# A change to a kernel

A Trainium2 kernel in raw Bass. Each change is traced through the code before it is run; then its result is given, and at the end why.

## The inputs

The reference program's inputs, by name, type and shape:

~~~text
x: float32 [32, 64, 256]
ctx_2048: float32 [32, 64, 256]
mask_BxS2_ik0: int32 [32, 64]
L0_xattn_q_w: float32 [256, 256]
L0_xattn_q_b: float32 [256]
L0_xattn_kv_w: float32 [256, 512]
L0_xattn_kv_b: float32 [512]
L0_xattn_out_w: float32 [256, 256]
L0_xattn_out_b: float32 [256]
L0_xattn_postnorm_w: float32 [256]
L0_xattn_mlp_w1: float32 [256, 1024]
L0_xattn_mlp_b1: float32 [1024]
L0_xattn_mlp_w2: float32 [1024, 256]
L0_xattn_mlp_b2: float32 [256]
L1_xattn_ln1_w: float32 [256]
L1_xattn_ln1_b: float32 [256]
L1_xattn_ln2_w: float32 [256]
L1_xattn_ln2_b: float32 [256]
L1_xattn_maa_x: float32 [256]
L1_xattn_maa_w: float32 [256]
L1_xattn_maa_k: float32 [256]
L1_xattn_maa_v: float32 [256]
L1_xattn_maa_r: float32 [256]
L1_xattn_maa_g: float32 [256]
L1_xattn_maa_w1: float32 [256, 160]
L1_xattn_maa_w2: float32 [5, 32, 256]
L1_xattn_time_decay: float32 [256]
L1_xattn_decay_w1: float32 [256, 64]
L1_xattn_decay_w2: float32 [64, 256]
L1_xattn_faaaa: float32 [32, 8, 1]
L1_xattn_Wr: float32 [256, 256]
L1_xattn_Wk: float32 [256, 256]
L1_xattn_Wv: float32 [256, 256]
L1_xattn_Wg: float32 [256, 256]
L1_xattn_Wo: float32 [256, 256]
L1_xattn_gn_w: float32 [256]
L1_xattn_gn_b: float32 [256]
L1_xattn_fmaa_k: float32 [256]
L1_xattn_fmaa_r: float32 [256]
L1_xattn_fWk: float32 [256, 256]
L1_xattn_fWr: float32 [256, 256]
L1_xattn_fWv: float32 [256, 256]
~~~

## The kernel

This version passes the check below. Parts that the changes do not touch are left out, as marked.

~~~python
from contextlib import ExitStack
import numpy as np
import concourse.bass as bass
from concourse import mybir
B, L, C = 32, 64, 256
KEYS = 2 * L
NH0, DH = 16, 16
NH1, S = 32, 8
F = 4 * C
MAA = 5
DM, DD = 32, 64
P = 128
H = C // P
GB = 4
T = GB * L
TT = T // P
GROUPS = B // GB
R = 4
NS = (GB // 2) * R
FC = F // P
EPS0, EPS1 = 1e-6, 1e-5
MASKED = -1e30
BANK_USES = [
# ... lines 24 to 32 left out
BANK_OF = {use: (b, k, len(uses)) for b, uses in enumerate(BANK_USES) for k, use in enumerate(uses)}
MIX_ORDER = (2, 1, 3, 0, 4)
SETUP = 7
def build(nc, io):
    f32, f32r = mybir.dt.float32, mybir.dt.float32r
    bf16, i32 = mybir.dt.bfloat16, mybir.dt.int32
    ALU, ACT, AX = mybir.AluOpType, mybir.ActivationFunctionType, mybir.AxisListType
    mult, add, sub, amax = ALU.mult, ALU.add, ALU.subtract, ALU.max
    with ExitStack() as ctx:
        def sb(name, shape, dt=f32):
            return ctx.enter_context(nc.sbuf_tensor(name, shape, dt))
        def seqs_of_halves(t):
            return t[:, :, :].rearrange("p h (b l) -> p h b l", l=L)
        def sem(name):
            return ctx.enter_context(nc.semaphore(name))
# ... lines 48 to 85 left out
        v_z = sb("v_z", [P, GB, H * R, 4, DH])
        nmax = sb("nmax", [P, NS, 4])
        den = sb("den", [P, NS, 4])
        rden = sb("rden", [P, NS, 4])
        prob = sb("prob", [P, 4, 4, KEYS])
        prob_T = sb("prob_T", [P, GB // 2, R, 4, P])
# ... lines 92 to 117 left out
        NR = 3
        state = sb("state", [P, NR, H * T])
        rs = sb("rs", [P, NR, H * T])
# ... lines 121 to 128 left out
        bank = [ctx.enter_context(nc.psum_tensor(f"bank{b}", [P, 512], f32)) for b in range(8)]
        bank_full = [sem(f"bank_full{b}") for b in range(8)]
        bank_free = [sem(f"bank_free{b}") for b in range(8)]
        def psum(use):
            return bank[BANK_OF[use][0]]
        def first(g):
            return isinstance(g, int) and g == 0
        def full(eng, use, g):
            b, k, n = BANK_OF[use]
            eng.wait_ge(bank_full[b], g * n + (k + 1))
        def room(eng, use, g):
            b, k, n = BANK_OF[use]
            if not first(g) or k:
                eng.wait_ge(bank_free[b], g * n + k)
        def taken(eng, use, g):
            b, k, n = BANK_OF[use]
            eng.wait_ge(bank_free[b], g * n + (k + 1))
        def filled(ins, use):
            ins.then_inc(bank_full[BANK_OF[use][0]], 1)
        def freed(ins, use):
            ins.then_inc(bank_free[BANK_OF[use][0]], 1)
# ... lines 150 to 163 left out
        s0_done, state_done, rs_done = sem("s0_done"), sem("state_done"), sem("rs_done")
# ... lines 165 to 167 left out
        def seqs(ap):
            return ap.rearrange("p (a l) -> p a l", l=L)
# ... lines 170 to 172 left out
        SMALL = [(b1, "b1"), (rows, "rows"), (cols, "cols"), (parity, "parity")]
# ... lines 174 to 180 left out
            def load_h(g):
                if not first(g):
                    full(sp, "v1", g - 1)
                sp.dma_start(h_T[:, :, :, :], io["h_T"][bass.ds(g, 1), :, :].rearrange(
                    "g p (h b k) -> p (g h) b k", h=H, b=GB)).then_inc(h_in, 16)
            def load_mask(g):
                if not first(g):
                    sp.wait_ge(mask_done, g)
                sp.dma_start(mask_i[:, :, :], io["mask"][:, bass.ds(g * GB, GB), :].broadcast_to([P, GB, L])).then_inc(mask_in, 16)
            def load_x(g):
                if not first(g):
                    taken(sp, "out", g - 1)
                sp.dma_start(x_tok[:, :, :], io["x"][bass.ds(g * T, T), :].rearrange(
                    "(t p) c -> p t c", p=P)).then_inc(x_in, 16)
            def store(g):
                sp.wait_ge(o_done, g + 1)
                sp.dma_start(io["out"][bass.ds(g * T, T), :].rearrange("(t p) c -> p t c", p=P),
                             o[:, :, :]).then_inc(out_done, 16)
# ... lines 199 to 217 left out
        def _(pe):
            mm = nc.tensor.matmul
            def project_T(use, w, x, g):
                room(pe, use, g)
                for m in range(H):
                    for k in range(H):
                        last = mm(psum(use)[:, m * T:(m + 1) * T], w[:, k, m * P:(m + 1) * P], x[:, k, :],
                                  start=k == 0, stop=k == H - 1)
                filled(last, use)
            def project_tok(use, x, w, g):
                room(pe, use, g)
                for t in range(TT):
                    for k in range(H):
                        last = mm(psum(use)[:, t * C:(t + 1) * C], x[:, k, t * P:(t + 1) * P], w[:, k, :],
                                  start=k == 0, stop=k == H - 1)
                filled(last, use)
            def turn(use, x, g):
                room(pe, use, g)
                for t in range(TT):
                    for h in range(H):
                        last = nc.tensor.transpose(psum(use)[:, h * T + t * P:h * T + (t + 1) * P],
                                                   x[:, t, h * P:(h + 1) * P], ident[:, :])
                filled(last, use)
            def q_proj(g):
                pe.wait_ge(h_in, g * 16 + 16)
                room(pe, "q", g)
                for m in range(H):
                    for k in range(H):
                        last = mm(psum("q")[:, m * T:(m + 1) * T], q_w[:, k, m * P:(m + 1) * P],
                                  h_T[:, k, :, L:KEYS], start=k == 0, stop=k == H - 1)
                filled(last, "q")
            def k_proj(m, g):
                room(pe, f"k{m}", g)
                for k in range(H):
                    last = mm(psum(f"k{m}")[:, :], k_w[:, k, m * P:(m + 1) * P], h_T[:, k, :, :],
                              start=k == 0, stop=k == H - 1)
                filled(last, f"k{m}")
            def v_proj(n, g):
                room(pe, f"v{n}", g)
                for j in range(2):
                    for k in range(H):
                        last = mm(psum(f"v{n}")[:, j * C:(j + 1) * C], h_T[:, k, 2 * n + j, :], v_w[:, k, :],
                                  start=k == 0, stop=k == H - 1)
                filled(last, f"v{n}")
            def scores(n, g):
                bp, r = n // R, n % R
                if n == 0:
                    taken(pe, "q", g)
                    taken(pe, "k0", g)
                    taken(pe, "k1", g)
                    pe.wait_ge(mask_done, g + 1)
                room(pe, f"s{n}", g)
                out = psum(f"s{n}")
                for j in range(4):
                    b, h = 2 * bp + j // 2, j % 2
                    mm(out[:, j * P:(j + 1) * P], q_T[32 * r:32 * r + 32, h, b, :, :],
                       k_T[32 * r:32 * r + 32, h, b, :], start=j == 0, stop=False, skip_group_check=True)
                filled(mm(out[:, :], ones[32 * r:32 * r + 1, :], mask[32 * r:32 * r + 1, 2 * bp:2 * bp + 2, :]
                          .unsqueeze(2).broadcast_to([1, 2, H, KEYS]), start=False, stop=True,
                          skip_group_check=True), f"s{n}")
            def turn_probs(n, g):
                pe.wait_ge(prob_done, g * NS + n + 1)
                room(pe, f"p{n}", g)
                for j in range(4):
                    last = nc.tensor.transpose(psum(f"p{n}")[:, j * P:(j + 1) * P], prob[:, n % 4, j, :], ident[:, :])
                filled(last, f"p{n}")
            def attend(bp, g):
                taken(pe, f"p{R * bp + 2}", g)
                taken(pe, f"p{R * bp + 3}", g)
                if bp:
                    taken(pe, "v1", g)
                room(pe, f"o{bp}", g)
                for j in range(4):
                    b, h = 2 * bp + j // 2, j % 2
                    c = h * P + (j // 2) * L
                    for par in range(2):
                        for r in range(R):
                            last = mm(psum(f"o{bp}")[32 * r:32 * r + 32, c:c + L],
                                      v_z[:, b, h * R + r, 2 * par:2 * par + 2, :],
                                      prob_T[:, bp, r, j, par * L:(par + 1) * L], start=par == 0, stop=par == 1)
                filled(last, f"o{bp}")
            def out_proj(g):
                taken(pe, "o1", g)
                project_tok("out", att_T, out_w, g)
            def turn_norm(g):
                pe.wait_ge(nrm_done, g + 1)
                turn("norm", nrm, g)
            def mlp_up(n, g):
                if n == 0:
                    taken(pe, "norm", g)
                room(pe, f"m{n}", g)
                for j in range(2):
                    c = (2 * n + j) * P
                    for k in range(H):
                        last = mm(psum(f"m{n}")[:, j * T:(j + 1) * T], w1[:, k, c:c + P], n_T[:, k, :],
                                  start=k == 0, stop=k == H - 1)
                filled(last, f"m{n}")
            def mlp_down(t, g):
                if t == 0:
                    room(pe, "mlp", g)
                for k in range(FC):
                    if t == 0 and k % 2 == 0:
                        taken(pe, f"m{k // 2}", g)
                    last = mm(psum("mlp")[:, t * C:(t + 1) * C], hid[:, k, t * P:(t + 1) * P], w2[:, k, :],
                              start=k == 0, stop=k == FC - 1)
                if t == TT - 1:
                    filled(last, "mlp")
            def turn_xa(g):
                pe.wait_ge(xh_done[0], g + 1)
                turn("xa", xh, g)
            def maa(g):
                pe.wait_ge(xx_done, g + 1)
                room(pe, "maa", g)
                for k in range(H):
                    mm(psum("maa")[:, 0:T], maa_w1[:, k, 0:P], xx[:, k, :], start=k == 0, stop=k == H - 1)
                for k in range(H):
                    last = mm(psum("maa")[0:DM, T:2 * T], maa_w1[:, k, P:P + DM], xx[:, k, :],
                              start=k == 0, stop=k == H - 1)
                filled(last, "maa")
            def mix(f, g):
                if f == MIX_ORDER[0]:
                    taken(pe, "maa", g)
                room(pe, f"mix{f}", g)
                for h in range(H):
                    if f < 4:
                        w, x = maa_w2[32 * f:32 * f + 32, h * P:(h + 1) * P], th[32 * f:32 * f + 32, :]
                    else:
                        w, x = maa_w2g[:, h * P:(h + 1) * P], thg[:, :]
                    last = mm(psum(f"mix{f}")[:, h * T:(h + 1) * T], w, x, start=True, stop=True)
                filled(last, f"mix{f}")
            def decay1(g):
                pe.wait_ge(mixed_done, g * MAA + MIX_ORDER.index(0) + 1)
                room(pe, "decay1", g)
                for k in range(H):
                    last = mm(psum("decay1")[0:DD, 0:T], decay_w1[:, k, :], mixed[:, 0, k, :],
                              start=k == 0, stop=k == H - 1)
                filled(last, "decay1")
            def decay2(g):
                taken(pe, "decay1", g)
                room(pe, "decay2", g)
                for h in range(H):
                    last = mm(psum("decay2")[:, h * T:(h + 1) * T], decay_w2[:, h * P:(h + 1) * P], d1[:, :],
                              start=True, stop=True)
                filled(last, "decay2")
            def proj(use, f, w, g):
                pe.wait_ge(mixed_done, g * MAA + MIX_ORDER.index(f) + 1)
                project_T(use, w, mixed[:, f, :, :], g)
            def v_centred(g):
                taken(pe, "v", g)
                room(pe, "vc", g)
                mm(psum("vc")[:, :], centre[:, :], v_hi[:, :], start=True, stop=False)
                filled(mm(psum("vc")[:, :], centre[:, :], v_lo[:, :], start=False, stop=True), "vc")
            def bonus_sum(g):
                pe.wait_ge(ruk_done, g + 1)
                room(pe, "bonus", g)
                filled(mm(psum("bonus")[:, :], block[:, :], ruk[:, :, :], start=True, stop=True), "bonus")
            def v_rep(t, g):
                room(pe, f"vr{t}", g)
                mm(psum(f"vr{t}")[:, :], rep[:, t, :], v_hi[:, :], start=True, stop=False)
                filled(mm(psum(f"vr{t}")[:, :], rep[:, t, :], v_lo[:, :], start=False, stop=True), f"vr{t}")
            def y_sum(t, g):
                pe.wait_ge(rs_done, g * S + t + 1)
                if t == 0:
                    room(pe, "y", g)
                last = mm(psum("y")[:, :], fold[:, t, :], rs[:, t % NR, :], start=t == 0, stop=t == S - 1)
                if t == S - 1:
                    filled(last, "y")
            def variance(g):
                pe.wait_ge(sq_done, g + 1)
                room(pe, "var", g)
                n = P // S
                for t in range(TT):
                    for h in range(H):
                        c = (t * H + h) * n
                        last = mm(psum("var")[:, c:c + n], sq[:, h, t * P:(t + 1) * P], mean16[:, :],
                                  start=True, stop=True)
                filled(last, "var")
            def turn_rstd(g):
                pe.wait_ge(gwide_done, g + 1)
                room(pe, "rstd", g)
                for t in range(TT):
                    for h in range(H):
                        last = nc.tensor.transpose(psum("rstd")[:, h * T + t * P:h * T + (t + 1) * P],
                                                   g_wide[:, t, h * P:(h + 1) * P], ident[:, :])
                filled(last, "rstd")
            def w_out(g):
                pe.wait_ge(z_done, g + 1)
                project_tok("wo", z, wo, g)
            def turn_xc(g):
                pe.wait_ge(xh_done[1], g + 1)
                turn("xc", xh2, g)
            def ffn_key(g):
                pe.wait_ge(xkr_done, g + 1)
                project_T("fk", fwk, xk2, g)
            def ffn_value(g):
                pe.wait_ge(kk_done, g + 1)
                project_tok("fv", kk, fwv, g)
            def both(g0, g1, g2):
                a, b, c = (g is not None for g in (g0, g1, g2))
                if a: q_proj(g0); k_proj(0, g0); v_proj(0, g0); k_proj(1, g0)
                if b: turn_xa(g1)
                if a: v_proj(1, g0)
                if b: maa(g1)
                for n in range(NS + 3):
                    if a and n < NS: scores(n, g0)
                    if c and n == 0: w_out(g2)
                    if b and n == 3: proj("k", 1, wk, g1)
                    if b and n == 4: proj("r", 3, wr, g1)
                    if b and n < MAA: mix(MIX_ORDER[n], g1)
                    if b and n == 2: proj("v", 2, wv, g1)
                    if c and n == 2: turn_xc(g2)
                    if b and n == 5: decay1(g1)
                    if c and n == 5: ffn_key(g2)
                    if a and n >= 3: turn_probs(n - 3, g0)
                    if b and n == 6: decay2(g1); proj("g", 4, wg, g1)
                    if c and n == 6: project_tok("fr", xr2, fwr, g2)
                    if b and n == 7: v_centred(g1)
                    if c and n == 7: ffn_value(g2)
                    if a and n == R + 3: attend(0, g0)
                    if b and n == 8: bonus_sum(g1); v_rep(0, g1)
                    if b and n == 9: v_rep(1, g1); v_rep(2, g1)
                    if b and n == 10: y_sum(0, g1); v_rep(3, g1)
                if a: attend(1, g0)
                if b: y_sum(1, g1); v_rep(4, g1)
                if a: out_proj(g0)
                for t in range(2, S):
                    if b:
                        y_sum(t, g1)
                        if t + 3 < S: v_rep(t + 3, g1)
                    if a and t == 3: turn_norm(g0)
                    if a and 4 <= t < 7: mlp_up(t - 4, g0)
                    if a and t == 6: mlp_up(3, g0)
                if a: mlp_down(0, g0)
                if b: variance(g1)
                if a: mlp_down(1, g0)
                if b: turn_rstd(g1)
            pe.wait_ge(l0_w, 16 * (len(L0_LOADS) + len(L0_LATER)))
            pe.wait_ge(setup, SETUP)
            both(0, None, None)
            pe.wait_ge(l1_w, 16 * len(L1_LOADS))
            pe.wait_ge(l1_const, 2)
            both(1, 0, None)
            with pe.Fori(2, GROUPS) as i:
                both(i, i - 1, i - 2)
            both(None, GROUPS - 1, GROUPS - 2)
            both(None, None, GROUPS - 1)
        @blk.scalar
        def _(act):
            fn = nc.scalar.activation
            def q_out(g):
                full(act, "q", g)
                for h in range(H):
                    for par in range(2):
                        last = fn(q_T[:, h, :, par, :], seqs(psum("q")[:, h * T:(h + 1) * T]), ACT.Identity,
                                  bias=q_bias[:, h, par:par + 1], scale=parity[:, par:par + 1])
                freed(last, "q")
            def k_out(m, g):
                full(act, f"k{m}", g)
                freed(fn(k_T[:, m, :, :], psum(f"k{m}")[:, :].rearrange("p (b k) -> p b k", b=GB),
                         ACT.Identity, bias=cols[:, KB, m:m + 1]), f"k{m}")
            def exps(n, g):
                act.wait_ge(nmax_done, g * NS + n + 1)
                for j in range(4):
                    last = fn(prob[:, n % 4, j, :], psum(f"s{n}")[:, j * P:(j + 1) * P], ACT.Exp,
                              bias=nmax[:, n, j:j + 1], accum_out=den[:, n, j:j + 1])
                freed(last, f"s{n}")
            def probs_T(n, g):
                if n == 0 and not first(g):
                    full(act, "mlp", g - 1)
                full(act, f"p{n}", g)
                freed(fn(prob_T[:, n // R, n % R, :, :], psum(f"p{n}")[:, :].rearrange("p (j q) -> p j q", j=4),
                         ACT.Copy), f"p{n}")
            def squares(g):
                taken(act, "out", g)
                for t in range(TT):
                    last = fn(nrm[:, t, :], res[:, t, :], ACT.Square, accum_out=ss[:, t:t + 1])
                last.then_inc(ss_done, 1)
            def norm_T(g):
                full(act, "norm", g)
                for h in range(H):
                    last = fn(n_T[:, h, :], psum("norm")[:, h * T:(h + 1) * T], ACT.Identity,
                              scale=cols[:, POST, h:h + 1])
                freed(last, "norm")
            def gelu(n, g):
                full(act, f"m{n}", g)
                for j in range(2):
                    c = 2 * n + j
                    last = fn(hid[:, c, :], psum(f"m{n}")[:, j * T:(j + 1) * T], ACT.Gelu_apprx_tanh,
                              bias=b1[:, c:c + 1])
                freed(last, f"m{n}")
            def maa_tanh(g):
                full(act, "maa", g)
                fn(th[:, :], psum("maa")[:, 0:T], ACT.Tanh)
                freed(fn(thg[:, :], psum("maa")[0:DM, T:2 * T], ACT.Tanh), "maa")
            def decay_tanh(g):
                full(act, "decay1", g)
                freed(fn(d1[:, :], psum("decay1")[0:DD, 0:T], ACT.Tanh), "decay1")
            def decays(g):
                full(act, "decay2", g)
                for h in range(H):
                    last = fn(ew[:, h, :, :], seqs(psum("decay2")[:, h * T:(h + 1) * T]), ACT.Exp,
                              bias=cols[:, TD, h:h + 1])
                freed(last, "decay2")
                taken(act, "decay2", g)
                fn(w_sh[:, :, :, 1:L].rearrange("p h b l -> p (h b) l"),
                   ew[:, :, :, 0:L - 1].rearrange("p h b l -> p (h b) l"), ACT.Exp, scale=-1.0).then_inc(w_done, 1)
            def keep(use, dst, g):
                full(act, use, g)
                freed(fn(dst, psum(use)[:, :], ACT.Copy), use)
            def v_high(g):
                full(act, "v", g)
                fn(v_hi[:, :], psum("v")[:, :], ACT.Copy).then_inc(vhi_done, 1)
            def gate_tanh(g):
                full(act, "g", g)
                act.wait_ge(w_done, g + 1)
                fn(gate[:, :, :], psum("g")[:, :], ACT.Tanh, scale=0.5).then_inc(tg_done, 1)
            def y_square(g):
                taken(act, "y", g)
                fn(sq[:, :, :], yc[:, :, :], ACT.Square).then_inc(sq_done, 1)
            def relu_square(g):
                full(act, "fk", g)
                freed(fn(kk[:, :, :], psum("fk")[:, :], ACT.Relu), "fk")
                taken(act, "fk", g)
                fn(kk[:, :, :], kk[:, :, :], ACT.Square).then_inc(kk_done, 1)
            def recept_tanh(g):
                full(act, "fr", g)
                freed(fn(tr[:, :, :], psum("fr")[:, :], ACT.Tanh, scale=0.5), "fr")
            def both(g0, g1, g2):
                a, b, c = (g is not None for g in (g0, g1, g2))
                if a: q_out(g0); k_out(0, g0); k_out(1, g0)
                if b: maa_tanh(g1)
                for n in range(NS + 3):
                    if a and n < NS: exps(n, g0)
                    if b and n == 2: v_high(g1)
                    if b and n == 3: keep("k", k1[:, :, :, :], g1)
                    if b and n == 4: keep("r", r1[:, :, :, :], g1)
                    if b and n == 5: decay_tanh(g1)
                    if c and n == 5: relu_square(g2)
                    if b and n == 6: decays(g1); gate_tanh(g1)
                    if c and n == 6: recept_tanh(g2)
                    if b and n == 7: keep("vc", v_c[:, :], g1)
                    if a and n >= 3 and n % 2: probs_T(n - 3, g0)
                if a: squares(g0); norm_T(g0)
                if a:
                    for n in range(FC // 2): gelu(n, g0)
                if b: y_square(g1)
            for dst, name in SMALL:
                act.dma_start(dst[:], io[name]).then_inc(small_w, 16)
            for dst, name in L1_LOADS:
                act.dma_start(dst[:], io[name]).then_inc(l1_w, 16)
            act.wait_ge(small_w, 16 * len(SMALL))
            act.wait_ge(setup, SETUP)
            both(0, None, None)
            both(1, 0, None)
            with act.Fori(2, GROUPS) as i:
                both(i, i - 1, i - 2)
            both(None, GROUPS - 1, GROUPS - 2)
            both(None, None, GROUPS - 1)
        @blk.gpsimd
        def _(pool):
            tt = nc.gpsimd.tensor_tensor
            def residuals(g, par):
                pool.wait_ge(x_in, g * 16 + 16)
                if not (isinstance(g, int) and g < 2):
                    taken(pool, "wo", g - 2)
                for dst, row, done in ((x1[:, par, :, :], B2, xb2_done), (x_ob[:, :, :], OB, xob_done)):
                    tt(dst, x_tok[:, :, :], rows[:, row, :].unsqueeze(1).broadcast_to([P, TT, C]),
                       add).then_inc(done, 1)
                    if row == B2:
                        pool.wait_ge(xb2_done, g + 1)
            def normalise(n, g):
                pool.wait_ge(rden_done, g * NS + n + 1)
                p = prob[:, n % 4, :, :]
                tt(p, p, rden[:, n, :].unsqueeze(2).broadcast_to([P, 4, KEYS]), mult).then_inc(prob_done, 1)
            def rms_power(g):
                pool.wait_ge(ssm_done, g + 1)
                tt(rms[:, :], ssm[:, :], power[:, :], ALU.pow).then_inc(rms_done, 1)
            def ln_power(i, g):
                pool.wait_ge(vare_done[i], g + 1)
                tt(rstd[:, i, :], vare[:, i, :], power[:, :], ALU.pow).then_inc(rstd_done[i], 1)
            def first_states(g):
                if not first(g):
                    pool.wait_ge(state_done, g * S)
                nc.gpsimd.tensor_copy(kv[:, :, :, 0], s0[:, bass.ds(g, 1), :, :].rearrange(
                    "p g s a -> p (g s) a")).then_inc(s0_done, 1)
            def add_xa(f, g):
                taken(pool, f"mix{f}", g)
                m = mixed[:, f, :, :].rearrange("p h (b l) -> p (h b) l", l=L)
                tt(m, m, xa[:, :, :, 1:L + 1].rearrange("p h b l -> p (h b) l"), add).then_inc(mixed_done, 1)
            def read_state(t, g):
                if t == 0:
                    taken(pool, "r", g)
                pool.wait_ge(state_done, g * S + t + 1)
                tt(rs[:, t % NR, :], r1[:, :, :, :].rearrange("p h b l -> p (h b l)"), state[:, t % NR, :],
                   mult).then_inc(rs_done, 1)
            def both(g0, g1, g2, par):
                a, b = g0 is not None, g1 is not None
                if b: ln_power(0, g1)
                if g2 is not None: ln_power(1, g2)
                if b: first_states(g1)
                for n in range(NS + 1):
                    if b and n < MAA: add_xa(MIX_ORDER[n], g1)
                    if a and n >= 1: normalise(n - 1, g0)
                    if a and n == 5: residuals(g0, par)
                if b: read_state(0, g1); read_state(1, g1); read_state(2, g1)
                if a: rms_power(g0)
                if b:
                    for t in range(3, S): read_state(t, g1)
            pool.wait_ge(small_w, 16 * len(SMALL))
            pool.wait_ge(setup, SETUP)
            both(0, None, None, 0)
            pool.wait_ge(l1_w, 16 * len(L1_LOADS))
            pool.wait_ge(l1_const, 2)
            both(1, 0, None, 1)
            with pool.Fori(2, GROUPS, 2) as i:
                both(i, i - 1, i - 2, 0)
                both(i + 1, i, i - 1, 1)
            both(None, GROUPS - 1, GROUPS - 2, 0)
            both(None, None, GROUPS - 1, 1)
        @blk.vector
        def _(dve):
            tt, ts, stt = nc.vector.tensor_tensor, nc.vector.tensor_scalar, nc.vector.scalar_tensor_tensor
            def v_out(n, g):
                full(dve, f"v{n}", g)
                for j in range(2):
                    last = tt(v_z[:, 2 * n + j, :, 0:4:3, :],
                              psum(f"v{n}")[:, j * C:(j + 1) * C].rearrange("p (r a d) -> p r a d", a=2, d=DH),
                              rows[:, VB, :].rearrange("p (r a d) -> p r a d", a=2, d=DH), add)
                freed(last, f"v{n}")
            def mask_row(g):
                dve.wait_ge(mask_in, g * 16 + 16)
                full(dve, "v0", g)
                ts(mask[:, :, 0:L], mask_i[:, :, :], 0, MASKED, ALU.is_equal, mult).then_inc(mask_done, 1)
            def row_max(n, g):
                full(dve, f"s{n}", g)
                nc.vector.tensor_reduce(nmax[:, n, :], psum(f"s{n}")[:, :].rearrange("p (j k) -> p j k", j=4),
                                        AX.X, amax, negate=True).then_inc(nmax_done, 1)
            def reciprocals(n, g):
                taken(dve, f"s{n}", g)
                nc.vector.reciprocal(rden[:, n, :], den[:, n, :]).then_inc(rden_done, 1)
            def probs_T(n, g):
                full(dve, f"p{n}", g)
                freed(nc.vector.tensor_copy(prob_T[:, n // R, n % R, :, :],
                                            psum(f"p{n}")[:, :].rearrange("p (j q) -> p j q", j=4)), f"p{n}")
            def att_out(bp, g):
                full(dve, f"o{bp}", g)
                freed(nc.vector.tensor_copy(att_T[:, :, bp * P:(bp + 1) * P],
                                            psum(f"o{bp}")[:, 0:H * P].rearrange("p (h q) -> p h q", h=H)), f"o{bp}")
            def residual(use, dst, x, x_done, g):
                if x_done is not None:
                    dve.wait_ge(x_done, g + 1)
                full(dve, use, g)
                freed(tt(dst, psum(use)[:, :].rearrange("p (t c) -> p t c", t=TT), x, add), use)
            def rms_mean(g):
                dve.wait_ge(ss_done, g + 1)
                ts(ssm[:, :], ss[:, :], 1.0 / C, EPS0, mult, add).then_inc(ssm_done, 1)
            def rms_norm(g):
                dve.wait_ge(rms_done, g + 1)
                taken(dve, "out", g)
                for t in range(TT):
                    last = ts(nrm[:, t, :], res[:, t, :], rms[:, t:t + 1], None, mult)
                last.then_inc(nrm_done, 1)
            def ln_stats(i, x, x_use, g):
                taken(dve, x_use, g)
                for t in range(TT):
                    last = nc.vector.bn_stats(stats[:, i, t, :], x[:, t, :])
                last.then_inc(stat_done[i], 1)
                dve.wait_ge(stat_done[i], g + 1)
                nc.vector.memset(carrier[:, :], 0.0)
                for t in range(TT):
                    last = nc.vector.bn_aggr(mv[:, i, t, :], stats[:, i, t, :])
                last.then_inc(mv_done[i], 1)
                dve.wait_ge(mv_done[i], g + 1)
                ts(vare[:, i, :], mv[:, i, :, 1], EPS1, None, add).then_inc(vare_done[i], 1)
            def ln_norm(i, x, dst, g):
                dve.wait_ge(rstd_done[i], g + 1)
                for t in range(TT):
                    last = ts(dst[:, t, :], x[:, t, :], mv[:, i, t, 0:1], rstd[:, i, t:t + 1], sub, mult)
                last.then_inc(xh_done[i], 1)
            def shifted(i, use, x, d, w, bias, g):
                full(dve, use, g)
                nc.vector.tensor_copy(x[:, :, :, 0].rearrange("p h b -> p (h b)"),
                                      edge[:, bass.ds(g, 1), 1 - i, :].rearrange("p g a -> p (g a)")
                                      ).then_inc(edge_done[i], 1)
                for h in range(H):
                    last = ts(x[:, h, :, 1:L + 1], seqs(psum(use)[:, h * T:(h + 1) * T]), cols[:, w, h:h + 1],
                              cols[:, bias, h:h + 1], mult, add)
                freed(last, use)
                dve.wait_ge(edge_done[i], g + 1)
                taken(dve, use, g)
                tt(d[:, :, :, :].rearrange("p h b l -> p (h b) l"),
                   x[:, :, :, 0:L].rearrange("p h b l -> p (h b) l"),
                   x[:, :, :, 1:L + 1].rearrange("p h b l -> p (h b) l"), sub).then_inc(sx_done[i], 1)
                dve.wait_ge(sx_done[i], g + 1)
            def lerp(dst, x, d, col, h):
                return stt(seqs(dst[:, h, :]), d[:, h, :, :], cols[:, col, h:h + 1], x[:, h, :, 1:L + 1], mult, add)
            def maa_in(g):
                for h in range(H):
                    last = lerp(xx, xa, sx, MAAX, h)
                last.then_inc(xx_done, 1)
            def mix_m(f, g):
                full(dve, f"mix{f}", g)
                for h in range(H):
                    last = stt(mixed[:, f, h, :], psum(f"mix{f}")[:, h * T:(h + 1) * T], cols[:, MAA0 + f, h:h + 1],
                               sx[:, h, :, :].rearrange("p b l -> p (b l)"), add, mult)
                freed(last, f"mix{f}")
            def v_low(g):
                dve.wait_ge(vhi_done, g + 1)
                freed(tt(v_lo[:, :], psum("v")[:, :], v_hi[:, :].bitcast(f32), sub), "v")
            def gate_out(g):
                dve.wait_ge(tg_done, g + 1)
                freed(stt(gate[:, :, :].rearrange("p h t -> p (h t)"), gate[:, :, :].rearrange("p h t -> p (h t)"),
                          1.0, psum("g")[:, :], add, mult), "g")
            def r_u_k(g):
                taken(dve, "r", g)
                for h in range(H):
                    last = stt(ruk[:, h, :], k1[:, h, :, :].rearrange("p b l -> p (b l)"), cols[:, U, h:h + 1],
                               r1[:, h, :, :].rearrange("p b l -> p (b l)"), mult, mult)
                last.then_inc(ruk_done, 1)
            def bonus_out(g):
                taken(dve, "vc", g)
                full(dve, "bonus", g)
                freed(tt(bonus[:, :], psum("bonus")[:, :], v_c[:, :], mult), "bonus")
            def scan(t, g):
                full(dve, f"vr{t}", g)
                if t == 0:
                    dve.wait_ge(w_done, g + 1)
                    dve.wait_ge(s0_done, g + 1)
                freed(tt(kv[:, t, :, 1:L], k1[:, :, :, 0:L - 1].rearrange("p h b l -> p (h b) l"),
                         psum(f"vr{t}")[:, :].rearrange("p (a l) -> p a l", l=L)[:, :, 0:L - 1], mult), f"vr{t}")
                if not first(g) or t >= NR:
                    dve.wait_ge(rs_done, g * S + (t - NR + 1 if t >= NR else 0))
                taken(dve, f"vr{t}", g)
                nc.vector.tensor_tensor_scan(state[:, t % NR, :], w_sh[:, :, :, :].rearrange("p h b l -> p (h b l)"),
                                             kv[:, t, :, :].rearrange("p a l -> p (a l)"), 0.0, mult,
                                             add).then_inc(state_done, 1)
            def y_out(g):
                full(dve, "y", g)
                taken(dve, "bonus", g)
                freed(tt(yc[:, :, :].rearrange("p h t -> p (h t)"), psum("y")[:, :], bonus[:, :], add), "y")
            def var_out(g):
                full(dve, "var", g)
                freed(ts(gv[:, :], psum("var")[:, 0:TT * NH1], EPS1, None, add), "var")
            def widen(g):
                taken(dve, "var", g)
                ts(g_rstd[:, :].bitcast(i32), gv[:, :].bitcast(i32), -0.5, float(0x5f3759df), mult,
                   add).then_inc(newton_done, 1)
                for n in range(3):
                    k = g * 10 + 3 * n
                    dve.wait_ge(newton_done, k + 1)
                    tt(g_t[:, :], g_rstd[:, :], g_rstd[:, :], mult).then_inc(newton_done, 1)
                    dve.wait_ge(newton_done, k + 2)
                    stt(g_t[:, :], g_t[:, :], -0.5, gv[:, :], mult, mult).then_inc(newton_done, 1)
                    dve.wait_ge(newton_done, k + 3)
                    stt(g_rstd[:, :], g_t[:, :], 1.5, g_rstd[:, :], add, mult).then_inc(newton_done, 1)
                dve.wait_ge(newton_done, g * 10 + 10)
                nc.vector.tensor_copy(g_wide[:, :, :].rearrange("p t (n s) -> p (t n) s", s=S),
                                      g_rstd[:, :].unsqueeze(2).broadcast_to([P, TT * NH1, S])
                                      ).then_inc(gwide_done, 1)
            def group_norm(g):
                full(dve, "rstd", g)
                freed(tt(z[:, :, :].rearrange("p h t -> p (h t)"), psum("rstd")[:, :],
                         yc[:, :, :].rearrange("p h t -> p (h t)"), mult), "rstd")
                taken(dve, "rstd", g)
                for h in range(H):
                    last = ts(z[:, h, :], z[:, h, :], gn_half[:, 0, h:h + 1], gn_half[:, 1, h:h + 1], mult, add)
                last.then_inc(z2_done, 1)
                dve.wait_ge(z2_done, g + 1)
                taken(dve, "g", g)
                tt(z[:, :, :], z[:, :, :], gate[:, :, :], mult).then_inc(z_done, 1)
            def ffn_in(g):
                for dst, col in ((xk2, FMK), (xr2, FMR)):
                    for h in range(H):
                        last = lerp(dst, xc, sc, col, h)
                last.then_inc(xkr_done, 1)
            def out(g):
                full(dve, "fv", g)
                taken(dve, "fr", g)
                freed(stt(tr[:, :, :].rearrange("p t c -> p (t c)"), tr[:, :, :].rearrange("p t c -> p (t c)"), 1.0,
                          psum("fv")[:, :], add, mult), "fv")
                if not first(g):
                    dve.wait_ge(out_done, g * 16)
                taken(dve, "fv", g)
                stt(o[:, :, :], tr[:, :, :], 0.5, x2[:, :, :], mult, add).then_inc(o_done, 1)
            def both(g0, g1, g2, par):
                a, b, c = (g is not None for g in (g0, g1, g2))
                if b:
                    ln_norm(0, x1[:, 1 - par, :, :], xh, g1)
                    shifted(0, "xa", xa, sx, LN1W, LN1B, g1)
                    maa_in(g1)
                if a: mask_row(g0); v_out(0, g0); v_out(1, g0)
                for n in range(NS + 3):
                    if a and n < NS: row_max(n, g0)
                    if b and n == 3: v_low(g1)
                    if b and n < MAA: mix_m(MIX_ORDER[n], g1)
                    if c and n == 0:
                        if not first(g2):
                            dve.wait_ge(o_done, g2)
                        residual("wo", x2[:, :, :], x1[:, par, :, :], None, g2)
                        ln_stats(1, x2, "wo", g2)
                    if c and n == 1: ln_norm(1, x2, xh2, g2)
                    if c and n == 3:
                        shifted(1, "xc", xc, sc, LN2W, LN2B, g2)
                        ffn_in(g2)
                    if a and 1 <= n <= NS: reciprocals(n - 1, g0)
                    if b and n == 6: r_u_k(g1)
                    if b and n == 7: gate_out(g1)
                    if a and n == 8: att_out(0, g0)
                    if a and n >= 3 and n % 2 == 0: probs_T(n - 3, g0)
                    if c and n == 8: out(g2)
                    if b and n == 8: bonus_out(g1)
                    if b and n == 9: scan(0, g1); scan(1, g1)
                if b: scan(2, g1)
                if a: att_out(1, g0)
                if b: scan(3, g1)
                if a: residual("out", res, x_ob[:, :, :], xob_done, g0)
                if b: scan(4, g1)
                if a: rms_mean(g0)
                if b: scan(5, g1)
                if a: rms_norm(g0)
                if b:
                    for t in range(6, S): scan(t, g1)
                    y_out(g1)
                    var_out(g1)
                    widen(g1)
                if a: residual("mlp", x1[:, par, :, :], x1[:, par, :, :], xb2_done, g0)
                if b: group_norm(g1)
                if a: ln_stats(0, x1[:, par, :, :], "mlp", g0)
            nc.vector.memset(w_sh[:, :, :, 0], 0.0).then_inc(setup, 1)
            nc.vector.memset(v_z[:, :, :, :, :], 0.0).then_inc(setup, 1)
            nc.vector.memset(mask[:, :, L:KEYS], 0.0).then_inc(setup, 1)
            nc.vector.memset(ones[:, :], 1.0).then_inc(setup, 1)
            nc.vector.memset(power[:, :], -0.5).then_inc(setup, 1)
            dve.wait_ge(small_w, 16 * len(SMALL))
            ts(gn_half[:, :, :], cols[:, GNW:GNB + 1, :], 0.5, None, mult).then_inc(setup, 1)
            for par in range(2):
                last = ts(q_bias[:, :, par], cols[:, QB, :], parity[:, par:par + 1], None, mult)
            last.then_inc(setup, 1)
            dve.wait_ge(setup, SETUP)
            both(0, None, None, 0)
            dve.wait_ge(l1_w, 16 * len(L1_LOADS))
            nc.vector.tensor_copy(rep[:, :, :], kv[:, 0:2, :, :].rearrange("p s a l -> p (s a l)")
                                  .rearrange("p (t m) -> p t m", t=S)).then_inc(l1_const, 1)
            nc.vector.tensor_copy(centre[:, :], kv[:, 2, 0:2, :].rearrange("p a l -> p (a l)")).then_inc(l1_const, 1)
            both(1, 0, None, 1)
            with dve.Fori(2, GROUPS, 2) as i:
                both(i, i - 1, i - 2, 0)
                both(i + 1, i, i - 1, 1)
            both(None, GROUPS - 1, GROUPS - 2, 0)
            both(None, None, GROUPS - 1, 1)
def shape_constants():
    p = np.arange(P)
    same = (p[:, None] // S == p[None, :] // S).astype(np.float32)
    at = (p[None, :] % S == np.arange(S)[:, None]).astype(np.float32)
    return {
        "ident": np.eye(P, dtype=np.float32),
        "block": same,
        "centre": np.eye(P, dtype=np.float32) - same / S,
        "mean16": np.ascontiguousarray((p[:, None] // S == np.arange(P // S)[None, :]).astype(np.float32) / S),
        "rep": np.ascontiguousarray((same[:, None, :] * at.T[:, :, None]).astype(np.float32)),
        "fold": np.ascontiguousarray((same[:, None, :] * (at[None, :, :] - 1 / S)).astype(np.float32)),
        "parity": np.stack([(p // DH % 2 == i).astype(np.float32) / DH for i in range(2)], axis=1),
    }
def kernel(**inputs):
    import concourse.bacc as bacc
    from concourse.bass_utils import run_bass_kernel_spmd
    a = {k: np.asarray(v) for k, v in inputs.items()}
    l0 = {k[len("L0_xattn_"):]: v for k, v in a.items() if k.startswith("L0_xattn_")}
    l1 = {k[len("L1_xattn_"):]: v for k, v in a.items() if k.startswith("L1_xattn_")}
    def rows_of(w):
        return np.ascontiguousarray(w.reshape(-1, P, w.shape[1]).transpose(1, 0, 2))
    def half_cols(v):
        return np.ascontiguousarray(v.reshape(-1, H, P).transpose(2, 0, 1))
    x, ctx = a["x"], a["ctx_2048"]
    h = np.concatenate([ctx, x], axis=1)
    h_T = h.reshape(GROUPS, GB, KEYS, H, P).transpose(0, 4, 3, 1, 2)
    vectors = [l0["q_b"], l0["kv_b"][0::2], l0["postnorm_w"], l1["ln1_w"], l1["ln1_b"], l1["ln2_w"], l1["ln2_b"],
               l1["maa_x"], l1["maa_w"], l1["maa_k"], l1["maa_v"], l1["maa_r"], l1["maa_g"], l1["time_decay"],
               l1["faaaa"].reshape(C), l1["gn_w"], l1["gn_b"], l1["fmaa_k"], l1["fmaa_r"]]
    s0 = ctx[:, 2:2 + S, :].reshape(GROUPS, GB, H, P, S).transpose(3, 0, 4, 2, 1)
    edge = ctx[:, 0:2, :].reshape(GROUPS, GB, 2, H, P).transpose(4, 0, 2, 3, 1)
    arrays = {
        "x": np.ascontiguousarray(x.reshape(B * L, C)),
        "h_T": np.ascontiguousarray(h_T).reshape(GROUPS, P, H * GB * KEYS),
        "q_w": rows_of(l0["q_w"]), "k_w": rows_of(l0["kv_w"][:, 0::2]), "v_w": rows_of(l0["kv_w"][:, 1::2]),
        "out_w": rows_of(l0["out_w"]), "w1": rows_of(l0["mlp_w1"]), "w2": rows_of(l0["mlp_w2"]),
        "b1": np.ascontiguousarray(l0["mlp_b1"].reshape(FC, P).T),
        "rows": np.ascontiguousarray(np.broadcast_to(
            np.stack([l0["kv_b"][1::2], l0["out_b"], l0["mlp_b2"]])[None], (P, 3, C))),
        "cols": half_cols(np.stack(vectors)),
        "mask": np.ascontiguousarray(a["mask_BxS2_ik0"]).reshape(1, B, L),
        "maa_w1": rows_of(l1["maa_w1"]),
        "maa_w2": np.ascontiguousarray(l1["maa_w2"][0:4].reshape(P, C)),
        "maa_w2g": np.ascontiguousarray(l1["maa_w2"][4]),
        "decay_w1": rows_of(l1["decay_w1"]), "decay_w2": l1["decay_w2"],
        "wr": rows_of(l1["Wr"].T), "wk": rows_of(l1["Wk"].T), "wv": rows_of(l1["Wv"].T), "wg": rows_of(l1["Wg"].T),
        "wo": rows_of(l1["Wo"].T), "fwk": rows_of(l1["fWk"].T), "fwr": rows_of(l1["fWr"].T),
        "fwv": rows_of(l1["fWv"].T),
        "s0": np.ascontiguousarray(s0).reshape(P, GROUPS, S, H * GB),
        "edge": np.ascontiguousarray(edge).reshape(P, GROUPS, 2, H * GB),
        **shape_constants(),
    }
    nc = bacc.Bacc("TRN2", target_bir_lowering=False, num_devices=1)
    io = {n: nc.dram_tensor(f"in_{n}", v.shape, mybir.dt.from_np(v.dtype), kind="ExternalInput").ap()
          for n, v in arrays.items()}
    io["out"] = nc.dram_tensor("out", (B * L, C), mybir.dt.float32, kind="ExternalOutput").ap()
    build(nc, io)
    r = run_bass_kernel_spmd(nc, [{f"in_{n}": v for n, v in arrays.items()}], core_ids=[0])
    return r.results[0]["out"].reshape(B, L, C)
~~~

## The check

Each version is built for the chip and then run in the instruction-level simulator with its race detector on. The run must end, and the outputs must be finite and agree with the reference within bounds. A version can fail by a data race, a semaphore race, a deadlock, NaN or inf, wrong values, a read of memory that it has not written, or a refusal by the build. The simulator fills memory that was never written with NaN and refuses most reads of bytes that still belong to an earlier tile.

## Change 1, to the kernel above

~~~diff
--- before.py
+++ after.py
@@ -416,16 +416,16 @@
                 a, b, c = (g is not None for g in (g0, g1, g2))
                 if a: q_proj(g0); k_proj(0, g0); v_proj(0, g0); k_proj(1, g0)
                 if b: turn_xa(g1)
-                if a: v_proj(1, g0)
+                if a: v_proj(1, g0); scores(0, g0)
                 if b: maa(g1)
                 for n in range(NS + 3):
-                    if a and n < NS: scores(n, g0)
+                    if a and 1 <= n < NS: scores(n, g0)
                     if c and n == 0: w_out(g2)
                     if b and n == 3: proj("k", 1, wk, g1)
                     if b and n == 4: proj("r", 3, wr, g1)
                     if b and n < MAA: mix(MIX_ORDER[n], g1)
+                    if c and n == 2: turn_xc(g2)
                     if b and n == 2: proj("v", 2, wv, g1)
-                    if c and n == 2: turn_xc(g2)
                     if b and n == 5: decay1(g1)
                     if c and n == 5: ffn_key(g2)
                     if a and n >= 3: turn_probs(n - 3, g0)
@@ -436,9 +436,10 @@
                     if a and n == R + 3: attend(0, g0)
                     if b and n == 8: bonus_sum(g1); v_rep(0, g1)
                     if b and n == 9: v_rep(1, g1); v_rep(2, g1)
-                    if b and n == 10: y_sum(0, g1); v_rep(3, g1)
+                    if b and n == 10: v_rep(3, g1)
+                if b: y_sum(0, g1); v_rep(4, g1)
                 if a: attend(1, g0)
-                if b: y_sum(1, g1); v_rep(4, g1)
+                if b: y_sum(1, g1)
                 if a: out_proj(g0)
                 for t in range(2, S):
                     if b:
@@ -619,10 +620,11 @@
                     if b and n < MAA: add_xa(MIX_ORDER[n], g1)
                     if a and n >= 1: normalise(n - 1, g0)
                     if a and n == 5: residuals(g0, par)
-                if b: read_state(0, g1); read_state(1, g1); read_state(2, g1)
+                if b:
+                    for t in range(4): read_state(t, g1)
                 if a: rms_power(g0)
                 if b:
-                    for t in range(3, S): read_state(t, g1)
+                    for t in range(4, S): read_state(t, g1)
             pool.wait_ge(small_w, 16 * len(SMALL))
             pool.wait_ge(setup, SETUP)
             both(0, None, None, 0)
@@ -790,22 +792,24 @@
                     for h in range(H):
                         last = lerp(dst, xc, sc, col, h)
                 last.then_inc(xkr_done, 1)
-            def out(g):
+            def value_gated(g):
                 full(dve, "fv", g)
                 taken(dve, "fr", g)
                 freed(stt(tr[:, :, :].rearrange("p t c -> p (t c)"), tr[:, :, :].rearrange("p t c -> p (t c)"), 1.0,
                           psum("fv")[:, :], add, mult), "fv")
+            def out(g):
                 if not first(g):
                     dve.wait_ge(out_done, g * 16)
                 taken(dve, "fv", g)
                 stt(o[:, :, :], tr[:, :, :], 0.5, x2[:, :, :], mult, add).then_inc(o_done, 1)
             def both(g0, g1, g2, par):
                 a, b, c = (g is not None for g in (g0, g1, g2))
+                if a: mask_row(g0)
                 if b:
                     ln_norm(0, x1[:, 1 - par, :, :], xh, g1)
                     shifted(0, "xa", xa, sx, LN1W, LN1B, g1)
                     maa_in(g1)
-                if a: mask_row(g0); v_out(0, g0); v_out(1, g0)
+                if a: v_out(0, g0); v_out(1, g0)
                 for n in range(NS + 3):
                     if a and n < NS: row_max(n, g0)
                     if b and n == 3: v_low(g1)
@@ -824,10 +828,10 @@
                     if b and n == 7: gate_out(g1)
                     if a and n == 8: att_out(0, g0)
                     if a and n >= 3 and n % 2 == 0: probs_T(n - 3, g0)
-                    if c and n == 8: out(g2)
+                    if c and n == 8: value_gated(g2)
                     if b and n == 8: bonus_out(g1)
-                    if b and n == 9: scan(0, g1); scan(1, g1)
-                if b: scan(2, g1)
+                    if b and n == 9: scan(0, g1)
+                if b: scan(1, g1); scan(2, g1)
                 if a: att_out(1, g0)
                 if b: scan(3, g1)
                 if a: residual("out", res, x_ob[:, :, :], xob_done, g0)
@@ -837,6 +841,8 @@
                 if a: rms_norm(g0)
                 if b:
                     for t in range(6, S): scan(t, g1)
+                if c: out(g2)
+                if b:
                     y_out(g1)
                     var_out(g1)
                     widen(g1)
~~~

### Trace

1. The diff, hunk by hunk.
 - PE `both`, start: `scores(0, g0)` moves ahead of `maa(g1)`. Touches the s0 and maa banks, `mask`, `q_T`, `k_T`, `mask_done`.
 - PE `both`, n == 2: `turn_xc(g2)` moves ahead of `proj("v", 2, wv, g1)`. Touches banks xc and v, `xh2`, `mixed`.
 - PE `both`, n == 10 and after: the order `y_sum(0), v_rep(3), attend(1), y_sum(1), v_rep(4)` becomes `v_rep(3), y_sum(0), v_rep(4), attend(1), y_sum(1)`. Touches banks y, vr3, vr4, o1 and the ring `rs`.
 - Pool: `read_state(3)` moves ahead of `rms_power`. Touches `rs[:, 0, :]`, `state_done`, `rs_done`.
 - DVE: `out` splits into `value_gated` (n == 8) and `out` (after the last scan). Touches `tr`, `o`, `x2`, `o_done`, fv's `bank_free`.
 - DVE: `mask_row` moves to the front. Touches `mask`, `mask_i`, `mask_done`.
 - DVE: `scan(1)` moves from n == 9 to after the loop. Touches vr1, `kv`, `state`.

2. `mask_row` first on DVE. Could it overwrite `mask` while group g-1's scores still read it? It runs `full(dve, "v0", g)`; `v_proj(0, g)` on PE follows every `scores(n, g-1)`, and the Trainium skill states that MATMULs start and complete in program order. Could it block DVE for ever? PE reaches v0 through q, k0 and v0, ahead of `turn_xa`, so v0 does not need `ln_norm` of this trip. Closed by the placement of `v_proj(0, g0)` before `turn_xa(g1)`.

3. `scores(0)` before `maa`. Its waits are `taken` of q, k0 and k1, which ACT gives in `q_out; k_out; k_out` ahead of `maa_tanh`, and `mask_done >= g+1`, which DVE now gives first. `room(pe, "s0", g)` depends on `BANK_USES`, which is left out. If s0 and maa shared a bank with maa earlier, the wait could not be met; no printed line shows that. What can be seen: a bank last used by xa or v1 is freed by `shifted` or `v_out`, neither of which waits for maa's matmul. No cycle on the printed lines.

4. `turn_xc` before `proj("v")`. It waits on `xh_done[1]`, given by DVE at n == 1, which needs `mix` 1 and scores 1, both issued by PE earlier. `proj("v")` needs `mixed_done` of index 0, given by Pool from `mix_m(2)` at n == 0. Whether xc and v share a bank is again in the lines left out.

5. `value_gated` and `out`. Does the later `out` leave `tr` or `x2` open to the next trip? Next trip's `residual("wo", x2...)` is behind `dve.wait_ge(o_done, g2)`, so `x2` is covered. The next `recept_tanh` writes `tr` after `full(act, "fr", g)`; PE issues fr after `ffn_key`, which waits on `xkr_done`, incremented by DVE after that `o_done` wait. `tr` is covered. `out` itself waits `taken(dve, "fv", g)`, so the in-place write is ordered before its read. Closed.

6. `scan(1)` later. DVE at n == 10 runs `probs_T(7)`, needing p7; PE issues `turn_probs(7)` before `v_rep(3)` at n == 10. So even if vr3 needs vr1 freed, DVE gets past `probs_T(7)` to `scan(1)`. `v_rep(4)` before `attend(1)`: if it needs vr1 or vr2, both scans precede `att_out(1)`. `y_sum(0)` needs `rs_done >= g*8+1`, from `read_state(0)` after `scan(0)`. No cycle.

7. `read_state(3)` before `rms_power`. It waits `state_done >= g*8+4`, from `scan(3)`, which DVE issues before `rms_mean`. `scan(3)` waits `rs_done >= g*8 + 1`, already given. No cycle.

8. The ring `rs` has NR = 3 slots. `read_state(t)` writes `rs[:, t % NR, :]`; `y_sum(t)` reads `rs[:, t % NR, :]`. So `read_state(3)` rewrites slot 0, which `y_sum(0)` reads, and `read_state(4)` rewrites slot 1, which `y_sum(1)` reads. What makes the write wait for the read? `read_state` has only `pool.wait_ge(state_done, g * S + t + 1)` (plus `taken(pool, "r", g)` at t == 0). No semaphore is incremented by `y_sum(0)`; only `t == S - 1` fills y. So the order must come through `scan(t)`, whose PE link is `full(dve, f"vr{t}", g)`, or through an earlier wait of Pool or DVE.

9. In the code before the change, PE issued `y_sum(0); v_rep(3)`, then `y_sum(1); v_rep(4)`, then `y_sum(t); v_rep(t+3)`. In-order PE completion made vr{t+3} full imply that `y_sum(t)` had read its slot. After the change the chain for t+3 = 3 and 4 is gone: `v_rep(3)` precedes `y_sum(0)` and `v_rep(4)` precedes `y_sum(1)`. From `t = 2`, `y_sum(2); v_rep(5)` keeps it.

10. Is there another edge with `a` true? DVE runs `att_out(1, g0)` between `scan(2)` and `scan(3)`; it waits for o1 full, and PE issues `attend(1)` after `y_sum(0)`. So `scan(3)`, hence `read_state(3)`, follows `y_sum(0)`. For slot 1, `residual("out", ...)` sits between `scan(3)` and `scan(4)`; it waits for out full, and `out_proj` is issued after `attend(1); y_sum(1)`. So `read_state(4)` follows `y_sum(1)`. All trips with g0 and g1 present, `both(1, 0, None)` and the loop i = 2..7, close this way.

11. The drain trip `both(None, GROUPS - 1, GROUPS - 2)` has g0 = None, g1 = 7, g2 = 6. PE: `v_rep(3, 7); y_sum(0, 7); v_rep(4, 7); y_sum(1, 7); y_sum(2, 7); v_rep(5, 7)`. DVE after the loop: `scan(1); scan(2); scan(3); scan(4); ...` with nothing between, since `att_out`, `residual`, `rms_mean` and `rms_norm` are all under `if a`, and `out(g2)` comes after `scan(7)`. Pool: `read_state(0..3)`, then 4..7; `rms_power` is skipped.

12. Edges into `read_state(3, 7)`: `state_done >= 60` from `scan(3)`. Edges into `scan(3)`: vr3 full (PE before `y_sum(0)`), `rs_done >= 57` (Pool's own `read_state(0)`), and its own freeing of vr3. Earlier DVE work this trip waits on vr0 to vr2, bonus, fv and such, all issued by PE before `y_sum(0, 7)`. Nothing waits on `y_sum(0, 7)`. So Pool's write of `rs[:, 0, :]` and PE's read of it in `y_sum(0, 7)` are unordered.

13. The same holds for slot 1: `read_state(4, 7)` needs `scan(4)`, which needs vr4, issued before `y_sum(1, 7)`, and `rs_done >= 58`. Any wait inside `room` for vr4 holds PE back, which only delays `y_sum(1)`; it adds no edge from `y_sum` to Pool. Hidden bank order cannot close it, since room waits order PE after others, not Pool after `y_sum`. `state` itself stays guarded by the `rs_done` wait in `scan`.

14. Weighing. The certain fault on the printed lines is the missing write-after-read order on `rs` slots 0 and 1 in the drain trip, where `att_out(1)` and `residual("out")` are absent. It is structural, so a race detector should report it whatever the timing. A hang from hidden bank order (s0 against maa, or v against xc) would come earlier but rests on lines left out. The forecast is a data race on `rs` between Pool's `read_state(3)` and PE's `y_sum(0)` for group 7.

Verdict before the run: it fails with a data race (chance of passing: 4 in 100).

### Result

The version failed with a data race.

~~~text
RaceCondition: Single-core race (core 0)
WRITE(rs) without proper synchronization with prior op READ(rs) which is PE instruction #2237, but this WRITE is only synchronized with PE instructions through #2236.
Prior Instruction I-1351 :  PE Matmult wait:S[bank_free7]>=42 out=[dt.float32@bank7_set:[[512, 128], [1, 512]]] in=[dt.float32@rs_set:[[1536, 128], [1, 512]], dt.float32@fold_set:[[1024, 128], [1, 128]]] start_tensor_calc=True stop_tensor_calc=False tile_size=(128, 128) tile_position=(0, 0) 
Current Instruction I-2159 :  PL TensorTensor wait:S[state_done]>=60 out=[dt.float32@rs_set:[[1536, 128], [1, 512]]] in=[dt.float32@r1_set:[[512, 128], [1, 512]], dt.float32@state_set:[[1536, 128], [1, 512]]] op=AluOpType.mult  update:S[rs_done]++1
~~~

## Trying a fix

Steps 11 and 12 found it. `state_done>=60` is 7 * 8 + 4, Pool's `read_state(3, 7)`; PE #2237, starting a sum, is `y_sum(0, 7)`, and #2236 likely ends `v_rep(3, 7)`. Step 13 names the twin, `v_rep(4)`. Each `y_sum(t)` must precede `v_rep(t + 3)`; reordering needs no new semaphore.

~~~diff
--- before.py
+++ after.py
@@ -437,8 +437,6 @@
                     if b and n == 8: bonus_sum(g1); v_rep(0, g1)
                     if b and n == 9: v_rep(1, g1); v_rep(2, g1)
-                    if b and n == 10: v_rep(3, g1)
-                if b: y_sum(0, g1); v_rep(4, g1)
+                if b: y_sum(0, g1); v_rep(3, g1); y_sum(1, g1); v_rep(4, g1)
                 if a: attend(1, g0)
-                if b: y_sum(1, g1)
                 if a: out_proj(g0)
                 for t in range(2, S):
~~~

With the patch, vr3 full implies `y_sum(0)` has read slot 0, and vr4 full implies the same for `y_sum(1)` and slot 1, in every trip. The new risk is `y_sum(1)` ahead of `attend(1)`: it waits for `read_state(1)` and `scan(1)`, neither of which needs o1, since `att_out(1)` comes after `scan(2)`. The room for vr4 ahead of `attend(1)` was already met in the failing run's earlier trips. A second fault hidden in the last trips is possible but unlikely. Chance of passing: 93 in 100.

The patched version passed the check.

The run confirms that moving `v_rep(3, g1)` behind `y_sum(0, g1)` and `v_rep(4, g1)` behind `y_sum(1, g1)` is enough for the check; the patched version was not run on a chip. It cures the fault. It puts each of the two replications back behind its sum. `v_rep(4, g1)` stays before `attend(1, g0)`, as in the change, and `y_sum(1, g1)` now comes before it too. The cause's "must precede" is too strong: in trips with `a`, step 10's waits also give the order, and a semaphore incremented by `y_sum`, with a wait on it ahead of Pool's write, could give it in every trip.

## Why change 1 failed

Another engine may rewrite a ring slot only after a wait, its own or one that reaches it through other engines, on the slot's last read or on something that completes after that read. The Trainium skill has MATMULs complete in program order, so in the original kernel `y_sum(0, g1); v_rep(3, g1)` made a full vr3 carry that read's completion through `scan(3)` to Pool.

The skill says engines synchronise only through semaphores and calls unsynced access to the same memory a real hazard. A chip is thus exposed too; whether bytes would spoil there was not tested.

The trace in hindsight. Steps 8, 9, 10 and 12 hold and decide the case; step 12 names the very pair that the run reported, in the trip that step 11 singled out.

Steps 3 and 4 rested on the left-out `BANK_USES`. The failing run got to group 7's drain trip without a hang, and the patched version leaves both moves in place and passes, which settles those doubts for the simulator.

Step 13's second race, on slot 1, was not named by the message. The patched version closes it too, since `y_sum(1, g1)` again precedes `v_rep(4, g1)`.

To carry over. When a reorder moves a ring slot's last read past the instruction whose completion indirectly released that slot, trace the release again in every trip variant, above all the drain trip, where the other stages' waits that may stand in for it are absent.
